# Two transformer blocks: dense attention, then three-branch latent attention, with FFNs

A Trainium2 kernel in raw Bass, and a series of changes to it. Each change is traced through the code, then its result is given.

The kernel sends 32 sequences of 256 tokens, one per turn of a `Fori` loop, through a dense attention block with an FFN and a three-branch attention block with an FFN. Each engine has its own instruction stream: `sp` loads constants, weights and `x0` and stores `y`, the tensor engine fills PSUM banks, the scalar and vector engines empty them, and `pool` does the inverse square roots, the splitting of keys and the second half of the rotary step. The `misc` banks alternate between two buffers in the order given by `MISC`, and `misc_full`, `misc_act` and `misc_dve` count their fills and emptyings. Other ordering between engines in the loops is by counting semaphores whose threshold in turn i is `i * PER_TURN[name] + n`, plus `FIRST_STORED` for `stored`. Before the loops, `c_loaded`, `w_turned`, `w_copied`, `set_dve` and `set_pool` order the loading and preparation of constants.

## The inputs

The reference program's inputs, by name, type and shape:

~~~text
L0_attn_a_x: float32 [32, 256, 128]
L0_attn_a_W_attn: float32 [384, 128]
L0_attn_a_b_attn: float32 [384]
L0_attn_a_W_proj: float32 [128, 128]
L0_attn_a_b_proj: float32 [128]
L0_attn_b_w_cq: float32 [128, 96]
L0_attn_b_g_qnorm: float32 [96]
L0_attn_b_w_dq_nope: float32 [96, 512]
L0_attn_b_w_dq_rope: float32 [96, 1024]
L0_attn_b_w_ckv: float32 [128, 32]
L0_attn_b_g_kvnorm: float32 [32]
L0_attn_b_w_dk_nope: float32 [32, 512]
L0_attn_b_w_dv: float32 [32, 512]
L0_attn_b_w_krope: float32 [128, 64]
L0_attn_b_w_imp: float32 [128, 1]
L0_attn_b_w_selk: float32 [128, 1536]
L0_attn_b_w_selv: float32 [128, 512]
L0_attn_b_w_wink: float32 [128, 1536]
L0_attn_b_w_winv: float32 [128, 512]
L0_attn_b_w_gate: float32 [128, 3]
L0_attn_b_w_proj: float32 [512, 128]
L0_ffn_w_gate: int32 [384, 128]
L0_ffn_w_up: int32 [384, 128]
L0_ffn_w_down: int32 [128, 384]
~~~

## The kernel

This version passes the check below. Parts that the changes do not touch are left out, as marked.

~~~python
from contextlib import ExitStack
import numpy as np
import concourse.bass as bass
from concourse import mybir
F32 = mybir.dt.float32
BF16 = mybir.dt.bfloat16
I32 = mybir.dt.int32
ALU = mybir.AluOpType
ACT = mybir.ActivationFunctionType
AX_X = mybir.AxisListType.X
NSEQ, T, C = 32, 256, 128
P = 128
TB = T // P
H = 16
DA = C // H
HID = 384
HC = HID // P
QL, KVL = 96, 32
NOPE, ROPE, VD = 32, 64, 32
DB = NOPE + ROPE
KEEP = 32
G = 4
NG = H // G
PARTS = 6
KA = PARTS * DA
SMALL = QL + KVL + ROPE + 3
KR, GT = QL + KVL, QL + KVL + ROPE
BIG = -1e30
FFN_SCALE = 1.0 / 127.0
LN_EPS, RMS_EPS = 1e-5, 1e-6
MISC = [(f"{name}{k}", engine) for name, n, engine in (
# ... lines 32 to 42 left out
MISC_AT = {name: n for n, (name, _) in enumerate(MISC)}
def misc_emptied(engine, before):
    return sum(e == engine for _, e in MISC[:before])
PER_TURN = dict(
# ... lines 47 to 59 left out
FIRST_STORED = 16
def build(nc, a, out):
    ctx = ExitStack()
    with ctx:
        def sb(name, shape, dt=F32):
            return ctx.enter_context(nc.sbuf_tensor(name, shape, dt))
        def bank(name):
            return ctx.enter_context(nc.psum_tensor(name, [P, 512], F32))
# ... lines 68 to 96 left out
        wselk = sb("wselk", [P, H, DB])
        wselv = sb("wselv", [P, H, VD])
        wwink = sb("wwink", [P, H, DB])
        wwinv = sb("wwinv", [P, H, VD])
        wproj = sb("wproj", [P, NG, C])
        spare = sb("spare", [P, 4])
        idle = sb("idle", [P, 4])
        x0 = sb("x0", [P, TB, C])
        x1 = sb("x1", [P, TB, C])
        x2 = sb("x2", [P, TB, C])
        x3 = sb("x3", [P, TB, C])
        y = sb("y", [P, TB, C])
        stats = sb("stats", [P, TB, 6])
# ... lines 110 to 118 left out
        kstack = sb("kstack", [P, TB, H, PARTS, DA], BF16)
        va = sb("va", [P, TB, H, DA + 1])
        negm = sb("negm", [P, TB, H])
        negm_sel = sb("negm_sel", [P, TB, H])
        shift = sb("shift", [48, 4, T], BF16)
        probs = sb("probs", [P, 2, 3, 512])
        rden = sb("rden", [P, 2, TB, G])
        ya = sb("ya", [P, TB, C])
        yaT = sb("yaT", [P, T])
        th = sb("th", [P, 2, T])
        hmid = sb("hmid", [P, 2, T])
        hT = sb("hT", [P, HC, T])
        small = sb("small", [P, TB, SMALL])
        imp = sb("imp", [P, T])
        work = sb("work", [P, T])
        icol = sb("icol", [P, TB])
        rank = sb("rank", [P, TB])
        keep = sb("keep", [P, TB])
        pos = sb("pos", [P, TB])
        onehot = sb("onehot", [P, TB, KEEP])
        z = sb("z", [P, 3])
        zmax = sb("zmax", [P, 1])
# ... lines 141 to 144 left out
        nT = sb("nT", [P, T])
        full = sb("full", [P, TB, H, DB])
        k1full = sb("k1full", [P, TB, H, DB])
        ksfull = sb("ksfull", [KEEP, H, DB])
        swapped = sb("swapped", [P, 2, G, ROPE])
        kr = sb("kr", [P, TB, ROPE])
# ... lines 151 to 155 left out
        kTa = k1T[0:KA, :, :].bitcast(BF16)[:, :, T:2 * T]
        ksT = sb("ksT", [DB, H, KEEP])
        xselT = sb("xselT", [P, KEEP])
        v1 = sb("v1", [P, TB, H, VD + 1])
        vw = sb("vw", [P, TB, H, VD + 1])
        vsel = sb("vsel", [P, NG, G, VD + 1])
        staged = full[:, :, :, :].rearrange("p n h d -> p (n h d)")[:, 0:(2 + H + NG) * P]
        part = k1full[:, :, :, :].rearrange("p n h d -> p (n h d)")\
            .rearrange("p (a n h d) -> p a n h d", a=3, n=TB, h=H)
        oT = sb("oT", [P, NG, T])
        misc = [bank("misc0"), bank("misc1")]
        sq = [bank("sq0"), bank("sq1")]
        sk = [bank("sk0"), bank("sk1")]
        ob = [bank("ob0"), bank("ob1")]
        s = {name: ctx.enter_context(nc.semaphore(f"s_{name}"))
             for name in (*PER_TURN, "c_loaded", "w_turned", "w_copied", "set_dve", "set_pool")}
        def at(i, name, n):
            return s[name], i * PER_TURN[name] + n + (FIRST_STORED if name == "stored" else 0)
        def halves(ap):
            return ap.bitcast(BF16)[:, 1::2]
        USES = [
            dict(m="A_m0", k=KA, q=qTa, key=kTa, v=va, d=DA, scale=DA ** -0.5, view=lambda ap: ap),
            dict(m="B_m10", k=DB, q=qT, key=k1T, v=v1, d=VD, scale=DB ** -0.5, view=halves),
            dict(m="B_m30", k=DB, q=qT, key=kwT, v=vw, d=VD, scale=DB ** -0.5, view=halves),
        ]
        SEL = len(USES)
        GROUPS = [(u, g) for u in range(SEL + 1) for g in range(NG)]
        def misc_count(name):
            n = MISC_AT[name]
            engine = MISC[n][1]
            return f"misc_{engine}", misc_emptied(engine, n + 1)
        TURNED = [
            ("L0_attn_a_W_attn", False, wqkv, HC), ("L0_attn_a_W_proj", False, wout, 1),
            ("L0_ffn_w_gate", True, wgate, HC), ("L0_ffn_w_up", True, wup, HC), ("L0_ffn_w_down", True, wdown, HC),
        ]
        heads = "p (h d) -> p h d"
        LOADED = [
            (ident[:, :], a["c_ident"]), (staged[:, 0:2 * P], a["c_masks"]), (staged[0:48, 2 * P:], a["c_rows"]),
            (before[:, :, :], a["c_before"]),
            (before_k[:, :], a["c_before_k"]), (slots[:, :], a["c_slots"]), (cosx[:, :, :], a["c_cos"]),
            (sinx[:, :, :], a["c_sin"]),
            (bqkv[:, :], a["L0_attn_a_b_attn"].partition_broadcast(P)),
            (bout[:, :], a["L0_attn_a_b_proj"].partition_broadcast(P)),
            (wsmall[:, 0:QL], a["L0_attn_b_w_cq"]), (wsmall[:, QL:KR], a["L0_attn_b_w_ckv"]),
            (wsmall[:, KR:GT], a["L0_attn_b_w_krope"]), (wsmall[:, GT:SMALL], a["L0_attn_b_w_gate"]),
# ... lines 201 to 213 left out
        def of_tokens(ap):
            return ap.rearrange("(n p) c -> p n c", p=P)
        block = ctx.enter_context(nc.Block())
        @block.sync
        def _(sp):
            for dst, src in LOADED:
                sp.dma_start(dst, src).then_inc(s["c_loaded"], 16)
            for n, (name, integer, _, k) in enumerate(TURNED):
                if n:
                    sp.wait_ge(s["w_turned"], n)
                src = a[name]
                src = src.rearrange("p (n c) -> p n c", c=P) if src.shape[0] == P else of_tokens(src)
                sp.dma_start((w_int if integer else w_raw)[:, 0:k, :], src).then_inc(s["c_loaded"], 16)
            sp.dma_start(x0[:, :, :], of_tokens(a["L0_attn_a_x"][0, :, :])).then_inc(s["x_loaded"], 16)
            with sp.Fori(0, NSEQ - 1) as i:
                sp.wait_ge(*at(i, "x_used", 1))
                sp.dma_start(x0[:, :, :], of_tokens(a["L0_attn_a_x"][i + 1, :, :])).then_inc(s["x_loaded"], 16)
                sp.wait_ge(*at(i, *misc_count("F1_out0")))
                sp.dma_start(of_tokens(out[i, :, :]), y[:, :, :]).then_inc(s["stored"], 16)
            sp.wait_ge(*at(NSEQ - 1, *misc_count("F1_out0")))
            sp.dma_start(of_tokens(out[NSEQ - 1, :, :]), y[:, :, :]).then_inc(s["stored"], 16)
            sp.wait_ge(*at(NSEQ, "stored", 0))
        @block.tensor
        def _(pe):
            for n, (name, integer, dst, k) in enumerate(TURNED):
                pe.wait_ge(s["c_loaded"], 16 * (len(LOADED) + n + 1))
                if integer:
                    pe.wait_ge(s["set_dve"], n - 1)
                if n:
                    pe.wait_ge(s["w_copied"], n)
                for c in range(k):
                    mm = pe.transpose(misc[0][:, c * P:(c + 1) * P], w_raw[:, c, :], ident[:, :])
                mm.then_inc(s["w_turned"], 1)
            pe.wait_ge(s["w_copied"], len(TURNED))
            pe.wait_ge(s["set_dve"], 4)
            pe.wait_ge(s["set_pool"], 1)
            with pe.Fori(0, NSEQ) as i:
                def fill(name):
                    n = MISC_AT[name]
                    if n >= 2:
                        pe.wait_ge(*at(i, *misc_count(MISC[n - 2][0])))
                    return misc[n % 2]
                def carry_waits():
                    pe.ldweights(ident_h[:, :], tile_position=(0, 0))
                def filled(mm):
                    mm.then_inc(s["misc_full"], 1)
                def taken(name):
                    pe.wait_ge(*at(i, *misc_count(name)))
                def normed(name, k):
                    b = fill(name)
                    pe.wait_ge(*at(i, "xn", k + 1))
                    for tb in range(TB):
                        mm = pe.transpose(b[:, tb * P:(tb + 1) * P], xn[:, tb, :], ident[:, :])
                    filled(mm)
                    taken(name)
                def max_scores(u, g):
                    use = USES[u]
                    k, view = use["k"], use["view"]
                    for t in range(3):
# ... lines 273 to 278 left out
                        for j, h in enumerate(hs):
                            pe.matmul(b[:, j * w:(j + 1) * w], view(use["q"][0:k, h, qb * P:(qb + 1) * P]),
                                      view(use["key"][0:k, h, 0:w]), start=(j == 0), stop=False,
                                      skip_group_check=True)
                        diagonal = b[:, :].rearrange("p (j w) -> p j w", w=w)[:, :, w - P:w]
                        pe.matmul(diagonal, ident_h[:, :], mask_q[:, :].unsqueeze(1).broadcast_to((P, len(hs), P)),
                                  start=False, stop=True, skip_group_check=True).then_inc(s["max_scores"], 1)
                def turn_maxima(name, count, m):
                    b = fill(name)
                    pe.wait_ge(*at(i, "max_found", count))
                    for tb in range(TB):
                        mm = pe.transpose(b[0:H, tb * P:(tb + 1) * P], m[:, tb, :], ident[:, :])
                    filled(mm)
                def t_scores(u, g):
                    use = USES[u]
                    k = use["k"]
                    if g == 0:
                        taken(use["m"])
                    for t in range(3):
# ... lines 298 to 304 left out
                        for j, h in enumerate(hs):
                            cols = b[:, j * w:(j + 1) * w]
                            pe.matmul(cols, row_of[:, h, :], shift[:, u, q0:T],
                                      start=(j == 0), stop=False, skip_group_check=True)
                            pe.matmul(cols, use["key"][0:k, h, kb * P:(kb + 1) * P], use["q"][0:k, h, q0:T],
                                      start=False, stop=False, skip_group_check=True)
                        diagonal = b[:, :].rearrange("p (j w) -> p j w", w=w)[:, :, 0:P]
                        pe.matmul(diagonal, ident_h[:, :], mask_k[:, :].unsqueeze(1).broadcast_to((P, len(hs), P)),
                                  start=False, stop=True, skip_group_check=True).then_inc(s["t_scores"], 1)
                def pv(u, g):
                    use = USES[u]
# ... lines 316 to 332 left out
                def turn_heads(name, src, n, sem, count):
                    tb, g = n // NG, n % NG
                    b = fill(f"{name}{n}")
                    pe.wait_ge(*at(i, sem, count))
                    for j in range(G):
                        mm = pe.transpose(b[0:DB, j * P:(j + 1) * P], src[:, tb, G * g + j, :], ident[:, :])
                    filled(mm)
                def project_heads(name, n, lhsT, w, rows):
                    b = fill(name)
                    g = n % NG
                    filled(pe.matmul(b[0:rows, 0:G * DB], lhsT, w[:, G * g:G * g + G, :], start=True, stop=True))
                def ffn(f):
# ... lines 345 to 351 left out
                    for tb in range(TB):
                        for c in range(HC):
                            mm = pe.matmul(b[:, tb * P:(tb + 1) * P], hT[:, c, tb * P:(tb + 1) * P],
                                           wdown[:, c * C:(c + 1) * C], start=(c == 0), stop=(c == HC - 1))
                    filled(mm)
                normed("A_xT0", 0)
                for tb in range(TB):
                    b = fill(f"A_qkv{tb}")
                    filled(pe.matmul(b[:, 0:3 * C], xnT[:, tb * P:(tb + 1) * P], wqkv[:, :], start=True, stop=True))
                for n in range(8):
                    tb, is_k, half = n // 4, n // 2 % 2, n % 2
                    b = fill(f"A_qkT{n}")[0:KA, :].bitcast(BF16)
                    pe.wait_ge(*at(i, "a_k" if is_k else "a_q", tb + 1))
                    carry_waits()
                    stack = kstack if is_k else qstack
                    for j in range(H // 2):
                        mm = pe.transpose(b[:, j * P:(j + 1) * P],
                                          stack[:, tb, half * 8 + j, :, :].rearrange("p s d -> p (s d)"), ident_h[:, :])
                    filled(mm)
                taken("A_qkT7")
# ... lines 372 to 381 left out
                for tb in range(TB):
                    mm = pe.transpose(b[:, tb * P:(tb + 1) * P], ya[:, tb, :], ident[:, :])
                filled(mm)
                b = fill("A_out0")
# ... lines 386 to 438 left out
                pe.matmul(b[:, 0:1], before_k[:, :], keep[:, 0:1], start=True, stop=True)
                pe.matmul(b[:, 1:2], ones[:, :], keep[:, 0:1], start=True, stop=False)
                filled(pe.matmul(b[:, 1:2], before_k[:, :], keep[:, 1:2], start=False, stop=True))
                b = fill("B_sel0")
                pe.wait_ge(*at(i, "onehot", 1))
                for tb in range(TB):
                    mm = pe.matmul(b[:, 0:KEEP], xn[:, tb, :], onehot[:, tb, :], start=(tb == 0), stop=(tb == 1))
                filled(mm)
                taken("B_sel0")
                for g in range(NG):
                    project_heads(f"B_ks{g}", g, xselT[:, :], wselk, KEEP)
                b = fill("B_vs0")
                for j in range(G):
                    mm = pe.matmul(b[KEEP * j:KEEP * (j + 1), 0:NG * VD], xselT[:, :], wselv[:, j::G, :],
                                   start=True, stop=True)
                filled(mm)
                b = fill("B_ksT0")
                pe.wait_ge(*at(i, "roped", 2 * TB * NG + NG))
                carry_waits()
                for h in range(H):
                    mm = pe.transpose(b[0:DB, h * KEEP:(h + 1) * KEEP], ksfull[:, h, :], ident[0:KEEP, 0:KEEP])
                filled(mm)
                taken("B_wT7")
                for g in range(NG):
                    t_scores(1, g)
# ... lines 464 to 468 left out
                for tb in range(TB):
                    n = 9 * NG + tb
                    pe.wait_ge(*at(i, "max_found", n - 1))
                    for h in range(H):
                        mm = pe.matmul(sq[n % 2][:, h * KEEP:(h + 1) * KEEP], halves(qT[:, h, tb * P:(tb + 1) * P]),
                                       halves(ksT[:, h, :]), start=(h == 0), stop=(h == H - 1),
                                       skip_group_check=True)
# ... lines 476 to 522 left out
        def _(act):
            for n, (name, integer, dst, k) in enumerate(TURNED):
                act.wait_ge(s["w_turned"], n + 1)
                act.activation(dst[:, :], misc[0][:, 0:k * P], ACT.Copy).then_inc(s["w_copied"], 1)
            with act.Fori(0, NSEQ) as i:
                def empty(name, *copies):
                    n = MISC_AT[name]
                    act.wait_ge(*at(i, "misc_full", n + 1))
                    for dst, src in copies:
                        ins = act.activation(dst, src(misc[n % 2]), ACT.Copy)
                    ins.then_inc(s["misc_act"], 1)
                def heads_out(name, dst, n):
                    tb, g = n // NG, n % NG
                    empty(f"{name}{n}", (dst[:, G * g:G * g + G, tb * P:(tb + 1) * P],
                                         lambda b: b[0:DB, :].rearrange("p (j t) -> p j t", t=P)))
                def exps(u, g):
                    n = NG * u + g
                    for t in range(3):
                        act.wait_ge(*at(i, "t_scores", 3 * n + t + 1))
                        if t == 0 and n >= 2:
                            act.wait_ge(*at(i, "pv", n - 1))
                        act.activation(probs[:, n % 2, t, :], sk[(3 * n + t) % 2][:, :], ACT.Exp,
                                       scale=USES[u]["scale"]).then_inc(s["probs"], 1)
                def ffn(f):
                    empty(f"F{f}_xT0", (xnT[:, :], lambda b: b[:, 0:T]))
                    for c in range(HC):
                        n = MISC_AT[f"F{f}_h{c}"]
                        act.wait_ge(*at(i, "misc_full", n + 1))
                        act.activation(th[:, c % 2, :], misc[n % 2][:, 0:T], ACT.Tanh, scale=0.5)\
                            .then_inc(s["tanh"], 1)
# ... lines 553 to 596 left out
        def _(dve):
            for n, (name, integer, _, k) in enumerate(TURNED):
                if integer:
                    dve.wait_ge(s["c_loaded"], 16 * (len(LOADED) + n + 1))
                    dve.tensor_scalar(w_raw[:, :, :], w_int[:, :, :], FFN_SCALE, None, ALU.mult)\
                        .then_inc(s["set_dve"], 1)
            dve.tensor_copy(ident_h[:, :], ident[:, :])
            dve.tensor_copy(mask_q[:, :], staged[:, 0:P])
            dve.tensor_copy(mask_k[:, :], staged[:, P:2 * P])
            dve.tensor_copy(row_of[:, :, :].rearrange("p h k -> p (h k)"), staged[0:48, 2 * P:(2 + H) * P])
            dve.tensor_copy(row_of_sel[:, :, :].rearrange("p g k -> p (g k)"), staged[0:48, (2 + H) * P:])
            dve.tensor_scalar(wq[:, :, :], wq[:, :, :], gcol[0:QL, 0:1], None, ALU.mult)
            dve.tensor_scalar(wkv[QL:P, :, :, :], wkv[QL:P, :, :, :], gcol[QL:P, 0:1], None, ALU.mult)
            dve.tensor_scalar(wsmall[:, KR:GT], wsmall[:, KR:GT], 1.0 / H, None, ALU.mult)
            dve.wait_ge(s["set_pool"], 1)
            for j in range(G):
                dve.memset(vsel[KEEP * j:KEEP * (j + 1), :, j, VD:VD + 1], 1.0)
            for v in (va, v1, vw):
                d = v.shape[3] - 1
                dve.memset(v[:, :, :, d:d + 1], 1.0)
            dve.memset(ones[:, :], 1.0)
            dve.memset(mean_of[:, :], 1.0 / T)
            dve.memset(wimp_all[:, :], 1.0).then_inc(s["dve_step"], 1)
            dve.wait_ge(s["dve_step"], 1)
            dve.memset(spare[:, 0:1], 0.0).then_inc(s["stored"], FIRST_STORED)
            dve.tensor_scalar(wimp_all[:, :], wimp_all[:, :], wimp[:, 0:1], None, ALU.mult).then_inc(s["set_dve"], 1)
            with dve.Fori(0, NSEQ) as i:
                step = [0]
                def then(ins):
                    step[0] += 1
                    ins.then_inc(s["dve_step"], 1)
                    dve.wait_ge(s["dve_step"], i * PER_TURN["dve_step"] + step[0] + 1)
                def full_bank(name):
                    n = MISC_AT[name]
                    dve.wait_ge(*at(i, "misc_full", n + 1))
                    return misc[n % 2]
                def emptied(ins):
                    ins.then_inc(s["misc_dve"], 1)
                def written(name):
                    dve.wait_ge(*at(i, *misc_count(name)))
                def norm(x, k, at_var):
                    for tb in range(TB):
                        ins = dve.bn_stats(stats[:, tb, :], x[:, tb, :])
                    then(ins)
                    dve.memset(spare[:, 1:2], 0.0)
                    for tb in range(TB):
                        ins = dve.bn_aggr(mv[:, tb, :], stats[:, tb, :])
                    then(ins)
                    dve.tensor_scalar(var[:, 0:TB], mv[:, :, 1], LN_EPS, None, ALU.add).then_inc(s["var"], 1)
                    dve.wait_ge(*at(i, "rstd", at_var + 1))
                    for tb in range(TB):
                        ins = dve.tensor_scalar(xn[:, tb, :], x[:, tb, :], mv[:, tb, 0:1], rstd[:, tb:tb + 1],
                                                ALU.subtract, ALU.mult)
                    ins.then_inc(s["xn"], 1)
                def maxima(u, g):
                    for t in range(3):
                        n = 3 * (NG * u + g) + t
                        dve.wait_ge(*at(i, "max_scores", n + 1))
                        h0, k, w = (G * g, G, P) if t == 0 else (G * g + 2 * t - 2, 2, T)
                        dve.tensor_reduce(negm[:, 0 if t == 0 else 1, h0:h0 + k],
                                          sq[n % 2][:, :].rearrange("p (j w) -> p j w", w=w), AX_X, ALU.max,
                                          negate=True).then_inc(s["max_found"], 1)
                def shifts(name, u):
                    b = full_bank(name)
                    then(dve.tensor_copy(shift[0:H, u, :], b[0:H, 0:T]))
                    emptied(dve.tensor_tensor(shift[32:32 + H, u, :], b[0:H, 0:T], shift[0:H, u, :], ALU.subtract))
                def scale_out(u, g, d, dst, by_gate):
                    n = NG * u + g
                    dve.wait_ge(*at(i, "pv", n + 1))
                    rd = rden[:, n % 2, :, :]
                    o = ob[n % 2][:, 0:TB * G * (d + 1)].rearrange("p (n j d) -> p n j d", n=TB, j=G)
                    then(dve.reciprocal(rd, o[:, :, :, d]))
                    if by_gate is not None:
                        then(dve.tensor_scalar(rd, rd, by_gate, None, ALU.mult))
                    dve.tensor_tensor(dst, o[:, :, :, 0:d], rd.unsqueeze(3).broadcast_to((P, TB, G, d)),
                                      ALU.mult).then_inc(s["o_used"], 1)
                def rope(name, n, dst, tb, rows, g):
                    b = full_bank(name)
                    v = b[0:rows, 0:G * DB].rearrange("p (j d) -> p j d", j=G)
                    if n >= 2:
                        dve.wait_ge(*at(i, "roped", n - 1))
                    dve.tensor_tensor(dst, v, cosx[0:rows, tb, :].unsqueeze(1).broadcast_to((rows, G, DB)), ALU.mult)
                    halves_swapped = v[:, :, NOPE:DB].rearrange("p j (e d) -> p j e d", e=2)[:, :, ::-1, :]
                    sines = sinx[0:rows, tb, :].rearrange("p (e d) -> p e d", e=2).unsqueeze(1)
                    emptied(dve.tensor_tensor(
                        swapped[0:rows, n % 2, :, :].rearrange("p j (e d) -> p j e d", e=2), halves_swapped,
                        sines.broadcast_to((rows, G, 2, ROPE // 2)), ALU.mult))
                def ffn(f, x, dst):
                    norm(x, 1 + 2 * f, 1 if f == 0 else 4)
                    for c in range(HC):
                        b = full_bank(f"F{f}_h{c}")
                        dve.wait_ge(*at(i, "tanh", HC * f + c + 1))
                        then(dve.scalar_tensor_tensor(out=hmid[:, c % 2, :], in0=th[:, c % 2, :], scalar=1.0,
                                                      in1=b[:, 0:T], op0=ALU.add, op1=ALU.mult))
                        emptied(dve.scalar_tensor_tensor(out=hT[:, c, :], in0=hmid[:, c % 2, :], scalar=0.5,
                                                         in1=b[:, T:2 * T], op0=ALU.mult, op1=ALU.mult))
                    b = full_bank(f"F{f}_out0")
                    if f:
                        dve.wait_ge(*at(i, "stored", 0))
                    ins = dve.tensor_tensor(dst[:, :, :], b[:, 0:T].rearrange("p (n c) -> p n c", c=C), x[:, :, :],
                                            ALU.add)
                    emptied(ins)
                    written(f"F{f}_out0")
                dve.wait_ge(*at(i, "x_loaded", 16))
                norm(x0, 0, 0)
                for tb in range(TB):
                    b = full_bank(f"A_qkv{tb}")
                    dve.tensor_tensor(va[:, tb, :, 0:DA], b[:, 2 * C:3 * C].rearrange("p (h d) -> p h d", h=H),
                                      bqkv[:, 2 * C:3 * C].rearrange("p (h d) -> p h d", h=H), ALU.add)
                    emptied(dve.tensor_tensor(qk[:, tb, :], b[:, 0:2 * C], bqkv[:, 0:2 * C], ALU.add))
                for tb in range(TB):
                    q = qk[:, tb, 0:C].rearrange("p (h d) -> p h d", h=H)
                    r = rest_q[:, :].rearrange("p (h d) -> p h d", h=H)
                    dve.wait_ge(*at(i, "misc_dve", misc_count(f"A_qkv{tb}")[1]))
                    then(dve.tensor_copy(qstack[:, tb, :, 0:3, :], q.unsqueeze(2).broadcast_to((P, H, 3, DA))))
                    then(dve.tensor_tensor(r, q, qstack[:, tb, :, 0, :], ALU.subtract))
                    then(dve.tensor_copy(qstack[:, tb, :, 3:5, :], r.unsqueeze(2).broadcast_to((P, H, 2, DA))))
# ... lines 714 to 744 left out
                for tb in range(TB):
                    dve.tensor_scalar(nrm[:, tb, 0:QL], small[:, tb, 0:QL], rstd[:, tb:tb + 1], None, ALU.mult)
                    ins = dve.tensor_scalar(nrm[:, tb, QL:P], small[:, tb, QL:KR], rstd[:, 2 + tb:3 + tb], None, ALU.mult)
                ins.then_inc(s["nrm"], 1)
                dve.wait_ge(*at(i, "z_exp", 1))
                then(dve.tensor_reduce(zmax[:, :], zexp[:, :], AX_X, ALU.add))
# ... lines 751 to 754 left out
                then(dve.tensor_tensor(kr_swapped[:, :, :].rearrange("p n (e d) -> p n e d", e=2),
                                       k.rearrange("p n (e d) -> p n e d", e=2)[:, :, ::-1, :],
                                       sinx[:, :, :].rearrange("p n (e d) -> p n e d", e=2), ALU.mult))
                dve.tensor_tensor(kr[:, :, :], kr[:, :, :], kr_swapped[:, :, :], ALU.add).then_inc(s["krope"], 1)
                dve.wait_ge(*at(i, *misc_count("B_imp0")))
                for tb in range(TB):
# ... lines 761 to 766 left out
                    then(dve.tensor_reduce(rank[:, tb:tb + 1], work[:, :], AX_X, ALU.add))
                dve.tensor_scalar(keep[:, :], rank[:, :], float(KEEP), None, ALU.is_lt).then_inc(s["picked"], 1)
                for n in range(TB * NG):
                    tb, g = n // NG, n % NG
# ... lines 771 to 780 left out
                for tb in range(TB):
                    ins = dve.tensor_scalar(onehot[:, tb, :], slots[:, :], pos[:, tb:tb + 1], keep[:, tb:tb + 1],
                                            ALU.is_equal, ALU.mult)
                ins.then_inc(s["onehot"], 1)
                for g in range(NG):
                    rope(f"B_ks{g}", 2 * TB * NG + g, ksfull[:, G * g:G * g + G, :], 0, KEEP, g)
# ... lines 787 to 796 left out
                for tb in range(TB):
                    n = 9 * NG + tb
                    dve.wait_ge(*at(i, "max_scores", n + 1))
                    dve.tensor_reduce(negm_sel[:, tb, :], sq[n % 2][:, :].rearrange("p (h w) -> p h w", w=KEEP), AX_X,
                                      ALU.max, negate=True).then_inc(s["max_found"], 1)
                shifts("B_m30", 2)
                shifts("B_m20", SEL)
                for g in range(NG):
                    scale_out(2, g, VD, part[:, 2, :, G * g:G * g + G, :], gate[:, 2:3])
                for g in range(NG):
                    scale_out(SEL, g, VD, part[:, 1, :, G * g:G * g + G, :], gate[:, 1:2])
                b = full_bank("B_out0")
                emptied(dve.tensor_tensor(x3[:, :, :], b[:, 0:T].rearrange("p (n c) -> p n c", c=C), x2[:, :, :], ALU.add))
                written("B_out0")
                ffn(1, x3, y)
                assert step[0] == PER_TURN["dve_step"], step[0]
        @block.gpsimd
        def _(pool):
            pool.memset(shift[:, :, :], 0.0)
            pool.memset(idle[:, :], 0.0)
            pool.memset(vsel[:, :, :, :], 0.0).then_inc(s["pool_step"], 1)
            pool.memset(minus_half[:, :], -0.5).then_inc(s["set_pool"], 1)
            pool.wait_ge(s["set_pool"], 1)
            with pool.Fori(0, NSEQ) as i:
                step = [0]
                def then(ins):
                    step[0] += 1
                    ins.then_inc(s["pool_step"], 1)
                    pool.wait_ge(s["pool_step"], i * PER_TURN["pool_step"] + step[0] + 1)
                def carry_waits():
                    pool.tensor_tensor(idle[:, 2:3], idle[:, 0:1], idle[:, 1:2], ALU.add)
                def rsqrt(k, n):
                    pool.wait_ge(*at(i, "var", k + 1))
                    pool.tensor_tensor(rstd[:, 0:n], var[:, 0:n], minus_half[:, 0:n], ALU.pow).then_inc(s["rstd"], 1)
                def add_swapped(n, name, dst, rows):
                    pool.wait_ge(*at(i, *misc_count(name)))
                    pool.tensor_tensor(dst, dst, swapped[0:rows, n % 2, :, :], ALU.add).then_inc(s["roped"], 1)
                rsqrt(0, TB)
                for tb in range(TB):
                    k = qk[:, tb, C:2 * C].rearrange("p (h d) -> p h d", h=H)
                    r = rest_k[:, :].rearrange("p (h d) -> p h d", h=H)
                    pool.wait_ge(*at(i, *misc_count(f"A_qkv{tb}")))
                    carry_waits()
                    pool.tensor_copy(kstack[:, tb, :, 3, :], k)
                    pool.tensor_copy(kstack[:, tb, :, 5, :], k)
                    then(pool.tensor_copy(kstack[:, tb, :, 0, :], k))
                    then(pool.tensor_tensor(r, k, kstack[:, tb, :, 0, :], ALU.subtract))
                    carry_waits()
                    pool.tensor_copy(kstack[:, tb, :, 4, :], r)
                    then(pool.tensor_copy(kstack[:, tb, :, 1, :], r))
                    pool.tensor_tensor(kstack[:, tb, :, 2, :], r, kstack[:, tb, :, 1, :], ALU.subtract)\
                        .then_inc(s["a_k"], 1)
                    pool.wait_ge(*at(i, "a_k", tb + 1))
                rsqrt(1, TB)
                rsqrt(2, TB)
                rsqrt(3, 2 * TB)
                pool.wait_ge(*at(i, "krope", 1))
                carry_waits()
                for tb in range(TB):
                    pool.tensor_copy(k1full[:, tb, :, NOPE:DB], kr[:, tb, :].unsqueeze(1).broadcast_to((P, H, ROPE)))\
                        .then_inc(s["k1_full"], 1)
                for w in range(2):
                    for n in range(TB * NG):
                        tb, g = n // NG, n % NG
                        add_swapped(TB * NG * w + n, f"B_{'qw'[w]}{n}", full[:, tb, G * g:G * g + G, NOPE:DB], P)
                for g in range(NG):
                    add_swapped(2 * TB * NG + g, f"B_ks{g}", ksfull[:, G * g:G * g + G, NOPE:DB], KEEP)
                pool.wait_ge(*at(i, "o_used", 3 * NG))
                then(pool.tensor_tensor(part[:, 0, :, :, :], part[:, 0, :, :, :], part[:, 2, :, :, :], ALU.add))
                pool.wait_ge(*at(i, "o_used", 4 * NG))
                pool.tensor_tensor(part[:, 0, :, :, :], part[:, 0, :, :, :], part[:, 1, :, :, :], ALU.add)\
                    .then_inc(s["b_sum"], 1)
                rsqrt(4, TB)
                assert step[0] == PER_TURN["pool_step"], step[0]
def constants():
    i, j = np.arange(P)[:, None], np.arange(P)[None, :]
    row_of = np.zeros((48, H, P), np.float32)
    row_of_sel = np.zeros((48, NG, P), np.float32)
    for h in range(H):
        for first in (0, 32):
            row_of[first + h, h, :] = 1
            row_of_sel[first + h, h // G, KEEP * (h % G):KEEP * (h % G + 1)] = 1
    token = np.arange(TB)[None, :, None] * P + np.arange(P)[:, None, None]
    freq = (1.0 / np.float32(10000.0) ** (np.arange(0, ROPE, 2, dtype=np.float32) / np.float32(ROPE))).astype(np.float32)
    angle = token.astype(np.float32) * freq
    cos, sin = np.cos(angle).astype(np.float32), np.sin(angle).astype(np.float32)
    return {
        "c_ident": np.eye(P, dtype=np.float32),
        "c_masks": np.concatenate([np.where(j > i, BIG, 0), np.where(i > j, BIG, 0)], axis=1).astype(np.float32),
        "c_rows": np.concatenate([row_of.reshape(48, -1), row_of_sel.reshape(48, -1)], axis=1),
        "c_before": (np.arange(T)[None, None, :] < token).astype(np.float32),
        "c_before_k": (i < j).astype(np.float32),
        "c_slots": np.tile(np.arange(KEEP, dtype=np.float32), (P, 1)),
        "c_cos": np.concatenate([np.ones((P, TB, NOPE), np.float32), cos, cos], axis=2),
        "c_sin": np.concatenate([-sin, sin], axis=2),
    }
INPUTS = ["L0_attn_a_x", "L0_attn_a_W_attn", "L0_attn_a_b_attn", "L0_attn_a_W_proj", "L0_attn_a_b_proj",
# ... lines 894 to 897 left out
def kernel(**inputs):
    import concourse.bacc as bacc
    from concourse.bass_utils import run_bass_kernel_spmd
    nc = bacc.Bacc("TRN2", target_bir_lowering=False, num_devices=1)
    arrays = {name: np.ascontiguousarray(inputs[name]) for name in INPUTS}
    arrays.update(constants())
    args = {name: nc.dram_tensor(name, v.shape, mybir.dt.from_np(v.dtype), kind="ExternalInput").ap()
            for name, v in arrays.items()}
    out = nc.dram_tensor("out", (NSEQ, T, C), F32, kind="ExternalOutput").ap()
    build(nc, args, out)
    r = run_bass_kernel_spmd(nc, [arrays], core_ids=[0])
    return r.results[0]["out"]
~~~

## The check

Each version is built for the chip and then run in the instruction-level simulator with its race detector on. The run must end, and the outputs must be finite and agree with the reference within bounds. A version can fail by a data race (a PSUM bank conflict among them), a semaphore race, a deadlock, NaN or inf, wrong values, a read of memory that it has not written, or a refusal by the build. The simulator fills memory that was never written with NaN and refuses most reads of bytes that still belong to an earlier tile.

## Change 1, to the kernel above

~~~diff
--- before.py
+++ after.py
@@ -159,7 +159,6 @@
         v1 = sb("v1", [P, TB, H, VD + 1])
         vw = sb("vw", [P, TB, H, VD + 1])
         vsel = sb("vsel", [P, NG, G, VD + 1])
-        staged = full[:, :, :, :].rearrange("p n h d -> p (n h d)")[:, 0:(2 + H + NG) * P]
         part = k1full[:, :, :, :].rearrange("p n h d -> p (n h d)")\
             .rearrange("p (a n h d) -> p a n h d", a=3, n=TB, h=H)
         oT = sb("oT", [P, NG, T])
@@ -190,8 +189,9 @@
         ]
         heads = "p (h d) -> p h d"
         LOADED = [
-            (ident[:, :], a["c_ident"]), (staged[:, 0:2 * P], a["c_masks"]), (staged[0:48, 2 * P:], a["c_rows"]),
-            (before[:, :, :], a["c_before"]),
+            (ident[:, :], a["c_ident"]), (ident_h[:, :], a["c_ident_h"]), (mask_q[:, :], a["c_mask_q"]),
+            (mask_k[:, :], a["c_mask_k"]), (row_of[:, :, :], a["c_row_of"]),
+            (row_of_sel[:, :, :], a["c_row_of_sel"]), (before[:, :, :], a["c_before"]),
             (before_k[:, :], a["c_before_k"]), (slots[:, :], a["c_slots"]), (cosx[:, :, :], a["c_cos"]),
             (sinx[:, :, :], a["c_sin"]),
             (bqkv[:, :], a["L0_attn_a_b_attn"].partition_broadcast(P)),
@@ -454,7 +454,6 @@
                 filled(mm)
                 b = fill("B_ksT0")
                 pe.wait_ge(*at(i, "roped", 2 * TB * NG + NG))
-                carry_waits()
                 for h in range(H):
                     mm = pe.transpose(b[0:DB, h * KEEP:(h + 1) * KEEP], ksfull[:, h, :], ident[0:KEEP, 0:KEEP])
                 filled(mm)
@@ -600,11 +599,6 @@
                     dve.wait_ge(s["c_loaded"], 16 * (len(LOADED) + n + 1))
                     dve.tensor_scalar(w_raw[:, :, :], w_int[:, :, :], FFN_SCALE, None, ALU.mult)\
                         .then_inc(s["set_dve"], 1)
-            dve.tensor_copy(ident_h[:, :], ident[:, :])
-            dve.tensor_copy(mask_q[:, :], staged[:, 0:P])
-            dve.tensor_copy(mask_k[:, :], staged[:, P:2 * P])
-            dve.tensor_copy(row_of[:, :, :].rearrange("p h k -> p (h k)"), staged[0:48, 2 * P:(2 + H) * P])
-            dve.tensor_copy(row_of_sel[:, :, :].rearrange("p g k -> p (g k)"), staged[0:48, (2 + H) * P:])
             dve.tensor_scalar(wq[:, :, :], wq[:, :, :], gcol[0:QL, 0:1], None, ALU.mult)
             dve.tensor_scalar(wkv[QL:P, :, :, :], wkv[QL:P, :, :, :], gcol[QL:P, 0:1], None, ALU.mult)
             dve.tensor_scalar(wsmall[:, KR:GT], wsmall[:, KR:GT], 1.0 / H, None, ALU.mult)
@@ -869,9 +863,11 @@
                 rsqrt(4, TB)
                 assert step[0] == PER_TURN["pool_step"], step[0]
 def constants():
+    import ml_dtypes
+    bf16 = ml_dtypes.bfloat16
     i, j = np.arange(P)[:, None], np.arange(P)[None, :]
-    row_of = np.zeros((48, H, P), np.float32)
-    row_of_sel = np.zeros((48, NG, P), np.float32)
+    row_of = np.zeros((48, H, P), bf16)
+    row_of_sel = np.zeros((48, NG, P), bf16)
     for h in range(H):
         for first in (0, 32):
             row_of[first + h, h, :] = 1
@@ -882,8 +878,11 @@
     cos, sin = np.cos(angle).astype(np.float32), np.sin(angle).astype(np.float32)
     return {
         "c_ident": np.eye(P, dtype=np.float32),
-        "c_masks": np.concatenate([np.where(j > i, BIG, 0), np.where(i > j, BIG, 0)], axis=1).astype(np.float32),
-        "c_rows": np.concatenate([row_of.reshape(48, -1), row_of_sel.reshape(48, -1)], axis=1),
+        "c_ident_h": np.eye(P, dtype=bf16),
+        "c_mask_q": np.where(j > i, BIG, 0).astype(bf16),
+        "c_mask_k": np.where(i > j, BIG, 0).astype(bf16),
+        "c_row_of": row_of,
+        "c_row_of_sel": row_of_sel,
         "c_before": (np.arange(T)[None, None, :] < token).astype(np.float32),
         "c_before_k": (i < j).astype(np.float32),
         "c_slots": np.tile(np.arange(KEEP, dtype=np.float32), (P, 1)),
~~~

Five constants (`ident_h`, both masks, `row_of`, `row_of_sel`) now arrive as bf16 by DMA rather than through `staged` and vector copies, and `carry_waits` before the `B_ksT0` transposes goes. Two things are to be checked: whether each of these buffers is completely loaded under `c_loaded` before its first reader, and whether the `ksfull` transposes read only after the `roped` count is reached.

The five buffers are now destinations in `LOADED`, each transfer adding 16 to `c_loaded`, and their host arrays are bf16. `sp` starts every `LOADED` transfer and the first `TURNED` transfer, then stops at `sp.wait_ge(s["w_turned"], n)` with n = 1. The tensor engine's first wait, with n = 0, is for `16 * (len(LOADED) + n + 1)`, the exact sum of everything started so far. One missing increment leaves the count short, so all five are complete when it passes. The printed readers in `max_scores`, `t_scores`, `carry_waits` and the `A_qkT` transposes run in the tensor engine's loop, behind that wait.

In one turn `add_swapped` raises `roped` 16 times for `full` and 4 times for `ksfull`. The wait asks for 2 * 2 * 4 + 4 = 20, so all four additions into `ksfull` have finished. It stands in the stream ahead of the transposes. `ksfull` is F32, and an F32 matmul loads its own weights, so no separate load can read it early. The deleted `ldweights` read only `ident_h` and supplied no transpose.

Verdict: it passes the check.

Result: the version passed the check.

## Change 2, on top of change 1

~~~diff
--- before.py
+++ after.py
@@ -454,6 +454,7 @@
                 filled(mm)
                 b = fill("B_ksT0")
                 pe.wait_ge(*at(i, "roped", 2 * TB * NG + NG))
+                carry_waits()
                 for h in range(H):
                     mm = pe.transpose(b[0:DB, h * KEEP:(h + 1) * KEEP], ksfull[:, h, :], ident[0:KEEP, 0:KEEP])
                 filled(mm)
@@ -602,9 +603,6 @@
             dve.tensor_scalar(wq[:, :, :], wq[:, :, :], gcol[0:QL, 0:1], None, ALU.mult)
             dve.tensor_scalar(wkv[QL:P, :, :, :], wkv[QL:P, :, :, :], gcol[QL:P, 0:1], None, ALU.mult)
             dve.tensor_scalar(wsmall[:, KR:GT], wsmall[:, KR:GT], 1.0 / H, None, ALU.mult)
-            dve.wait_ge(s["set_pool"], 1)
-            for j in range(G):
-                dve.memset(vsel[KEEP * j:KEEP * (j + 1), :, j, VD:VD + 1], 1.0)
             for v in (va, v1, vw):
                 d = v.shape[3] - 1
                 dve.memset(v[:, :, :, d:d + 1], 1.0)
@@ -632,7 +630,6 @@
                     for tb in range(TB):
                         ins = dve.bn_stats(stats[:, tb, :], x[:, tb, :])
                     then(ins)
-                    dve.memset(spare[:, 1:2], 0.0)
                     for tb in range(TB):
                         ins = dve.bn_aggr(mv[:, tb, :], stats[:, tb, :])
                     then(ins)
~~~

The change puts `carry_waits` before the `B_ksT0` transposes, and deletes the vector engine's `set_pool` wait, its memsets of 1.0 into `vsel`, and the `spare` memset between `bn_stats` and `bn_aggr`. Two things are to be checked: whether `bn_aggr` reads `stats` only after `bn_stats` has written it, and whether column `VD` of `vsel` holds 1.0 in each head's rows when the `SEL` matmuls read it.

`then(ins)` stands on the second `bn_stats`. It raises `dve_step` by 1 on completion, and the vector engine waits for `i * PER_TURN["dve_step"] + step[0] + 1`, where the last 1 is the set-up increment on `wimp_all`. In turn 0 the first such wait is for 2, which needs that `bn_stats` to complete. `bn_aggr` issues behind the wait, and the deleted memset touched only `spare`. This place holds.

`vsel` has VD + 1 = 33 columns per head. `pool.memset(vsel[:, :, :, :], 0.0)` zeroes all of them, and the ones in column 32 came from the deleted loop. The remaining loop `for v in (va, v1, vw)` passes over `vsel`, and the `B_vs0` matmuls make `NG * VD` columns, 32 per head, with nothing for column 32.

The `SEL` matmuls therefore sum every probability times 0, and column 32 of their output is 0. `scale_out(SEL, 0, ...)` then runs `dve.reciprocal(rd, o[:, :, :, d])` with d = 32. The reciprocal of 0 is infinite in all 128 x 2 x 4 entries of that `rden` slot.

Verdict: it produces NaN or inf.

Result: the version produced NaN or inf.

~~~text
NonfiniteError: rden has 1024 nonfinite elements, 100%
~~~

## Change 3, on top of change 1

~~~diff
--- before.py
+++ after.py
@@ -100,7 +100,6 @@
         wwinv = sb("wwinv", [P, H, VD])
         wproj = sb("wproj", [P, NG, C])
         spare = sb("spare", [P, 4])
-        idle = sb("idle", [P, 4])
         x0 = sb("x0", [P, TB, C])
         x1 = sb("x1", [P, TB, C])
         x2 = sb("x2", [P, TB, C])
@@ -253,8 +252,8 @@
                     if n >= 2:
                         pe.wait_ge(*at(i, *misc_count(MISC[n - 2][0])))
                     return misc[n % 2]
-                def carry_waits():
-                    pe.ldweights(ident_h[:, :], tile_position=(0, 0))
+                def on_constant():
+                    pe.wait_ge(s["set_dve"], 4)
                 def filled(mm):
                     mm.then_inc(s["misc_full"], 1)
                 def taken(name):
@@ -286,6 +285,7 @@
                 def turn_maxima(name, count, m):
                     b = fill(name)
                     pe.wait_ge(*at(i, "max_found", count))
+                    on_constant()
                     for tb in range(TB):
                         mm = pe.transpose(b[0:H, tb * P:(tb + 1) * P], m[:, tb, :], ident[:, :])
                     filled(mm)
@@ -362,7 +362,7 @@
                     tb, is_k, half = n // 4, n // 2 % 2, n % 2
                     b = fill(f"A_qkT{n}")[0:KA, :].bitcast(BF16)
                     pe.wait_ge(*at(i, "a_k" if is_k else "a_q", tb + 1))
-                    carry_waits()
+                    on_constant()
                     stack = kstack if is_k else qstack
                     for j in range(H // 2):
                         mm = pe.transpose(b[:, j * P:(j + 1) * P],
@@ -454,6 +454,7 @@
                 filled(mm)
                 b = fill("B_ksT0")
                 pe.wait_ge(*at(i, "roped", 2 * TB * NG + NG))
+                on_constant()
                 for h in range(H):
                     mm = pe.transpose(b[0:DB, h * KEEP:(h + 1) * KEEP], ksfull[:, h, :], ident[0:KEEP, 0:KEEP])
                 filled(mm)
@@ -632,7 +633,7 @@
                     for tb in range(TB):
                         ins = dve.bn_stats(stats[:, tb, :], x[:, tb, :])
                     then(ins)
-                    dve.memset(spare[:, 1:2], 0.0)
+                    dve.wait_ge(s["set_pool"], 1)
                     for tb in range(TB):
                         ins = dve.bn_aggr(mv[:, tb, :], stats[:, tb, :])
                     then(ins)
@@ -807,7 +808,6 @@
         @block.gpsimd
         def _(pool):
             pool.memset(shift[:, :, :], 0.0)
-            pool.memset(idle[:, :], 0.0)
             pool.memset(vsel[:, :, :, :], 0.0).then_inc(s["pool_step"], 1)
             pool.memset(minus_half[:, :], -0.5).then_inc(s["set_pool"], 1)
             pool.wait_ge(s["set_pool"], 1)
@@ -817,8 +817,8 @@
                     step[0] += 1
                     ins.then_inc(s["pool_step"], 1)
                     pool.wait_ge(s["pool_step"], i * PER_TURN["pool_step"] + step[0] + 1)
-                def carry_waits():
-                    pool.tensor_tensor(idle[:, 2:3], idle[:, 0:1], idle[:, 1:2], ALU.add)
+                def on_constant():
+                    pool.wait_ge(s["set_pool"], 1)
                 def rsqrt(k, n):
                     pool.wait_ge(*at(i, "var", k + 1))
                     pool.tensor_tensor(rstd[:, 0:n], var[:, 0:n], minus_half[:, 0:n], ALU.pow).then_inc(s["rstd"], 1)
@@ -830,12 +830,12 @@
                     k = qk[:, tb, C:2 * C].rearrange("p (h d) -> p h d", h=H)
                     r = rest_k[:, :].rearrange("p (h d) -> p h d", h=H)
                     pool.wait_ge(*at(i, *misc_count(f"A_qkv{tb}")))
-                    carry_waits()
+                    on_constant()
                     pool.tensor_copy(kstack[:, tb, :, 3, :], k)
                     pool.tensor_copy(kstack[:, tb, :, 5, :], k)
                     then(pool.tensor_copy(kstack[:, tb, :, 0, :], k))
                     then(pool.tensor_tensor(r, k, kstack[:, tb, :, 0, :], ALU.subtract))
-                    carry_waits()
+                    on_constant()
                     pool.tensor_copy(kstack[:, tb, :, 4, :], r)
                     then(pool.tensor_copy(kstack[:, tb, :, 1, :], r))
                     pool.tensor_tensor(kstack[:, tb, :, 2, :], r, kstack[:, tb, :, 1, :], ALU.subtract)\
@@ -845,7 +845,7 @@
                 rsqrt(2, TB)
                 rsqrt(3, 2 * TB)
                 pool.wait_ge(*at(i, "krope", 1))
-                carry_waits()
+                on_constant()
                 for tb in range(TB):
                     pool.tensor_copy(k1full[:, tb, :, NOPE:DB], kr[:, tb, :].unsqueeze(1).broadcast_to((P, H, ROPE)))\
                         .then_inc(s["k1_full"], 1)
~~~

The change replaces the `carry_waits` instructions and the `spare` memset in `norm` with waits on `set_dve` or `set_pool`, adds such waits in `turn_maxima` and at `B_ksT0`, and removes `idle`. Two things are to be checked: whether the `max_found`, `a_q`, `a_k` and `roped` waits hold back every operand read of the transposes, and whether `bn_aggr` reads `stats` only after `bn_stats` finishes.

Each group of transposes has its wait ahead of it in the tensor engine's own stream: `max_found` in `turn_maxima`, `a_q` or `a_k` at `A_qkT`, `roped` at `B_ksT0`. The Trainium skill, "Debugging Trainium Hangs", shows a wait as an instruction of its own at which the engine's program stands, with a weight load behind it that carries a second wait. Here the wait that the load could carry is the one on `set_dve`, so the data wait stands ahead of the load and both operands are read after it. `a_k` rises once per `tb`, on the last write into `kstack[:, tb]`, and the wait asks for `tb + 1`. `roped` rises 16 + 4 times a turn, and 20 are asked for. The removed `ldweights` supplied no transpose with weights. The added wait for `set_dve` at 4 was already passed before the loop, so it blocks nothing.

In `norm`, `then(ins)` increments `dve_step` when the second `bn_stats` completes, and the vector engine waits for that count before it reaches `bn_aggr`. The wait that replaces the memset asks for `set_pool` at 1, which the vector engine already awaited in set-up. The removed memset wrote only `spare`, and `idle` goes together with its memset and its one reader. On `pool`, the waits for `A_qkv`, `pool_step` and `krope` still stand ahead of the copies that need them.

Verdict: it passes the check.

Result: the version passed the check.

## Change 4, on top of change 3

~~~diff
--- before.py
+++ after.py
@@ -121,11 +121,11 @@
         negm_sel = sb("negm_sel", [P, TB, H])
         shift = sb("shift", [48, 4, T], BF16)
         probs = sb("probs", [P, 2, 3, 512])
-        rden = sb("rden", [P, 2, TB, G])
+        rden = sb("rden", [P, TB, G])
         ya = sb("ya", [P, TB, C])
         yaT = sb("yaT", [P, T])
         th = sb("th", [P, 2, T])
-        hmid = sb("hmid", [P, 2, T])
+        hmid = sb("hmid", [P, T])
         hT = sb("hT", [P, HC, T])
         small = sb("small", [P, TB, SMALL])
         imp = sb("imp", [P, T])
@@ -454,7 +454,6 @@
                 filled(mm)
                 b = fill("B_ksT0")
                 pe.wait_ge(*at(i, "roped", 2 * TB * NG + NG))
-                on_constant()
                 for h in range(H):
                     mm = pe.transpose(b[0:DB, h * KEEP:(h + 1) * KEEP], ksfull[:, h, :], ident[0:KEEP, 0:KEEP])
                 filled(mm)
@@ -603,9 +602,6 @@
             dve.tensor_scalar(wq[:, :, :], wq[:, :, :], gcol[0:QL, 0:1], None, ALU.mult)
             dve.tensor_scalar(wkv[QL:P, :, :, :], wkv[QL:P, :, :, :], gcol[QL:P, 0:1], None, ALU.mult)
             dve.tensor_scalar(wsmall[:, KR:GT], wsmall[:, KR:GT], 1.0 / H, None, ALU.mult)
-            dve.wait_ge(s["set_pool"], 1)
-            for j in range(G):
-                dve.memset(vsel[KEEP * j:KEEP * (j + 1), :, j, VD:VD + 1], 1.0)
             for v in (va, v1, vw):
                 d = v.shape[3] - 1
                 dve.memset(v[:, :, :, d:d + 1], 1.0)
@@ -633,7 +629,6 @@
                     for tb in range(TB):
                         ins = dve.bn_stats(stats[:, tb, :], x[:, tb, :])
                     then(ins)
-                    dve.wait_ge(s["set_pool"], 1)
                     for tb in range(TB):
                         ins = dve.bn_aggr(mv[:, tb, :], stats[:, tb, :])
                     then(ins)
@@ -658,12 +653,11 @@
                 def scale_out(u, g, d, dst, by_gate):
                     n = NG * u + g
                     dve.wait_ge(*at(i, "pv", n + 1))
-                    rd = rden[:, n % 2, :, :]
                     o = ob[n % 2][:, 0:TB * G * (d + 1)].rearrange("p (n j d) -> p n j d", n=TB, j=G)
-                    then(dve.reciprocal(rd, o[:, :, :, d]))
+                    then(dve.reciprocal(rden[:, :, :], o[:, :, :, d]))
                     if by_gate is not None:
-                        then(dve.tensor_scalar(rd, rd, by_gate, None, ALU.mult))
-                    dve.tensor_tensor(dst, o[:, :, :, 0:d], rd.unsqueeze(3).broadcast_to((P, TB, G, d)),
+                        then(dve.tensor_scalar(rden[:, :, :], rden[:, :, :], by_gate, None, ALU.mult))
+                    dve.tensor_tensor(dst, o[:, :, :, 0:d], rden[:, :, :].unsqueeze(3).broadcast_to((P, TB, G, d)),
                                       ALU.mult).then_inc(s["o_used"], 1)
                 def rope(name, n, dst, tb, rows, g):
                     b = full_bank(name)
@@ -681,9 +675,9 @@
                     for c in range(HC):
                         b = full_bank(f"F{f}_h{c}")
                         dve.wait_ge(*at(i, "tanh", HC * f + c + 1))
-                        then(dve.scalar_tensor_tensor(out=hmid[:, c % 2, :], in0=th[:, c % 2, :], scalar=1.0,
+                        then(dve.scalar_tensor_tensor(out=hmid[:, :], in0=th[:, c % 2, :], scalar=1.0,
                                                       in1=b[:, 0:T], op0=ALU.add, op1=ALU.mult))
-                        emptied(dve.scalar_tensor_tensor(out=hT[:, c, :], in0=hmid[:, c % 2, :], scalar=0.5,
+                        emptied(dve.scalar_tensor_tensor(out=hT[:, c, :], in0=hmid[:, :], scalar=0.5,
                                                          in1=b[:, T:2 * T], op0=ALU.mult, op1=ALU.mult))
                     b = full_bank(f"F{f}_out0")
                     if f:
@@ -809,6 +803,9 @@
         def _(pool):
             pool.memset(shift[:, :, :], 0.0)
             pool.memset(vsel[:, :, :, :], 0.0).then_inc(s["pool_step"], 1)
+            pool.wait_ge(s["pool_step"], 1)
+            for j in range(G):
+                pool.memset(vsel[KEEP * j:KEEP * (j + 1), :, j, VD:VD + 1], 1.0)
             pool.memset(minus_half[:, :], -0.5).then_inc(s["set_pool"], 1)
             pool.wait_ge(s["set_pool"], 1)
             with pool.Fori(0, NSEQ) as i:
@@ -817,8 +814,6 @@
                     step[0] += 1
                     ins.then_inc(s["pool_step"], 1)
                     pool.wait_ge(s["pool_step"], i * PER_TURN["pool_step"] + step[0] + 1)
-                def on_constant():
-                    pool.wait_ge(s["set_pool"], 1)
                 def rsqrt(k, n):
                     pool.wait_ge(*at(i, "var", k + 1))
                     pool.tensor_tensor(rstd[:, 0:n], var[:, 0:n], minus_half[:, 0:n], ALU.pow).then_inc(s["rstd"], 1)
@@ -830,12 +825,10 @@
                     k = qk[:, tb, C:2 * C].rearrange("p (h d) -> p h d", h=H)
                     r = rest_k[:, :].rearrange("p (h d) -> p h d", h=H)
                     pool.wait_ge(*at(i, *misc_count(f"A_qkv{tb}")))
-                    on_constant()
                     pool.tensor_copy(kstack[:, tb, :, 3, :], k)
                     pool.tensor_copy(kstack[:, tb, :, 5, :], k)
                     then(pool.tensor_copy(kstack[:, tb, :, 0, :], k))
                     then(pool.tensor_tensor(r, k, kstack[:, tb, :, 0, :], ALU.subtract))
-                    on_constant()
                     pool.tensor_copy(kstack[:, tb, :, 4, :], r)
                     then(pool.tensor_copy(kstack[:, tb, :, 1, :], r))
                     pool.tensor_tensor(kstack[:, tb, :, 2, :], r, kstack[:, tb, :, 1, :], ALU.subtract)\
@@ -845,7 +838,6 @@
                 rsqrt(2, TB)
                 rsqrt(3, 2 * TB)
                 pool.wait_ge(*at(i, "krope", 1))
-                on_constant()
                 for tb in range(TB):
                     pool.tensor_copy(k1full[:, tb, :, NOPE:DB], kr[:, tb, :].unsqueeze(1).broadcast_to((P, H, ROPE)))\
                         .then_inc(s["k1_full"], 1)
~~~

The change single-buffers `rden` and `hmid`, moves the 1.0 memsets of `vsel` to `pool`, and drops the constant waits at `B_ksT0`, in `norm` and on `pool`. Two things are to be checked: whether every read of `rden` and `hmid` is ordered before the next write to the same bytes, and whether `set_pool` orders `vsel`'s memsets before its users on other engines.

In `scale_out` the last reader of `rden` is the product that raises `o_used`, and the next writer is the next call's reciprocal, behind it on the vector queue. `hmid` has one writer and one reader per `c`, with `then` between them, and the next writer again stands behind the reader. That queue is strict FIFO, but that alone does not show that each value is consumed before it is overwritten.

`set_pool` rides on the `minus_half` memset, which completes when all eight Q7 cores finish it. Cores 0 and 1 do their shares of the ones memsets first, so other engines see `vsel` filled.

On the Pool queue itself, each ones memset spans 32 partitions, two cores' work counted from its first partition. For j = 1, core 0 writes partitions 32 to 47. In `minus_half`, core 2 writes them. `pool.wait_ge(s["pool_step"], 1)` covers nothing after the zeroing, and the `set_pool` wait comes later. By the Trainium skill, "GPSIMD Engine Reference", a core moves on once its own share is done, so core 2 can write while core 0 still does: a data race, though the bytes differ.

Verdict: it fails with a data race.

Result: the version failed with a data race.

~~~text
RaceCondition: Serialization hazard (Pool instruction with Q7 core 0 writing SBUF partitions 32-47 then Pool instruction with Q7 core 2 writing SBUF partitions 32-47): the earlier instruction is Pool instruction #8 and engine Pool is only synchronized with Pool instructions through #6 when the current instruction issues; two Q7 cores both reading, or both writing, the same 16 SBUF partitions at the same time can corrupt data and hang the Pool engine (seen on trn2 hardware). Make the Pool engine wait for the earlier instruction's completion before it issues the current one.
Earlier instruction:
I-2932 :  PL Memset out=[dt.float32@vsel_set+16961:[[528, 32], [132, 4]]] mode=Const constant=1065353216 
Current instruction:
I-2935 :  PL Memset out=[dt.float32@minus_half_set:[[4, 128], [1, 4]]] mode=Const constant=3204448256  update:S[s_set_pool]++1
~~~
